# A change to a kernel

A Trainium2 kernel in raw Bass. Each change is traced through the code before it is run; then its result is given, and at the end why.

## The inputs

From the reference program:

~~~python
kernel_name = 'mk_gnn_ffn_d1_gnn_r8_df4d04'
~~~

The reference program's inputs, by name, type and shape:

~~~text
x: float32 [12500, 256]
src: int32 [200000]
dst: int32 [200000]
L0_gnn_W1: float32 [256, 256]
L0_gnn_b1: float32 [256]
L0_gnn_W2: float32 [256, 256]
L0_gnn_b2: float32 [256]
L0_gnn_W3: float32 [256, 256]
L0_gnn_b3: float32 [256]
L0_ffn_W_gat: float32 [256, 16]
L0_ffn_att_src: float32 [4, 4]
L0_ffn_att_dst: float32 [4, 4]
L0_ffn_b_gat: float32 [16]
L0_ffn_ln_gamma: float32 [16]
L0_ffn_ln_beta: float32 [16]
L0_ffn_W1: float32 [4, 256, 512]
L0_ffn_b1: float32 [4, 512]
L0_ffn_W2: float32 [4, 512, 256]
L0_ffn_b2: float32 [4, 256]
L0_ffn_edge_index: int32 [2, 131072]
~~~

## The kernel

This version passes the check below. Parts that the changes do not touch are left out, as marked.

~~~python
from contextlib import ExitStack
import concourse.bass as bass
from concourse import mybir
ALU = mybir.AluOpType
ACT = mybir.ActivationFunctionType
F32 = mybir.dt.float32
BF16 = mybir.dt.bfloat16
I32 = mybir.dt.int32
AX = mybir.AxisListType
P = 128
U = 16
SRC_BITS = 14
NO_DST = 255
LAPS = 24
LAST = (16, 8, 4)
# ... lines 16 to 21 left out
        self.eng, self.sem, self.n = eng, sem, 0
# ... lines 23 to 26 left out
def build(nc, x, src, dst, gnn_w, gnn_b, w_gat, att_src, att_dst, b_gat, ln_gamma, ln_beta,
# ... lines 28 to 40 left out
    C1 = -(-E1 // (4 * P)) * 4
    E1P = P * C1
    REST1 = E1 - (P - 1) * C1
    COLS2 = E2 // P
    PAIRS = NB // 2
    assert 4 * LAPS * U + sum(LAST) == C1 and max(LAST) <= U and len(LAST) <= 4 and 0 < REST1 <= C1
    assert E2 == P * COLS2 and COLS2 == 1024
    assert NB % 2 == 0 and N < 1 << SRC_BITS and C1 % SEARCH == 0
# ... lines 49 to 58 left out
    with ExitStack() as ctx:
# ... lines 60 to 62 left out
        def sem(name):
            s = nc.alloc_semaphore(name=name)
            phase_sems.append(s)
            return s
# ... lines 67 to 75 left out
        ps = ctx.enter_context(nc.psum_tensor("ps", [P, 8, 512], F32))
# ... lines 77 to 83 left out
        idx = [sb("idx1", [P, C1], I32), sb("idx2", [P, COLS2], I32)]
        keep1 = sb("keep_within_node", [P, C1])
# ... lines 86 to 132 left out
        s_c, s_iota = sem("constants_ready"), sem("iota_done")
# ... lines 134 to 485 left out
        def order_and_normalise(src_ap, dst_ap):
# ... lines 487 to 491 left out
            C, CK = C1, 2048
# ... lines 493 to 546 left out
            with nc.Block() as block:
# ... lines 548 to 563 left out
                def _(pool):
# ... lines 565 to 572 left out
                    nc.gpsimd.affine_select(out=lower[:], in_=lower[:], compare_op=ALU.is_gt, fill=0.0,
                                            base=0, pattern=[[1, P]], channel_multiplier=-1).then_inc(s_c, 1)
# ... lines 575 to 588 left out
                def _(dve):
# ... lines 590 to 599 left out
                    dve.wait_ge(s_c, 1)
# ... lines 601 to 612 left out
                def _(pe):
                    pe.wait_ge(s_c, 1)
# ... lines 615 to 772 left out
                    link(nc.vector.tensor_scalar(has, cnt, 1.0, None, ALU.min))
                    link(nc.vector.tensor_tensor(t, begin, cnt, ALU.add))
                    link(nc.vector.tensor_scalar(t, t, -float(E1P + 1), None, ALU.add))
                    link(nc.vector.tensor_tensor(t, t, has, ALU.mult))
                    link(nc.vector.tensor_scalar(t, t, float(E1P), None, ALU.add))
                    link(nc.vector.tensor_copy(take1[:], t))
                @block.tensor
                def _(pe):
                    count_hots(pe, P, HALVES, ps[:, 5, 0:NB], s_hot, s_free, s_cnt)
                    pe.wait_ge(s_cc, 1)
                    nc.tensor.matmul(ps[:, 6, 0:NB], ones[:], cnt, start=True, stop=True)
                    nc.tensor.matmul(ps[:, 6, NB:2 * NB], lower[:], cnt, start=True, stop=True).then_inc(s_pre, 1)
                    pe.wait_ge(s_blk, 1)
                    nc.tensor.matmul(ps[:, 7, 0:NB], up, blocks[:, 0:NB], start=True, stop=False)
                    nc.tensor.matmul(ps[:, 7, 0:NB], wrap, blocks[:, 1:NB + 1], start=False, stop=True).then_inc(s_blkn, 1)
                    for c in range(CHUNKS):
                        b0, b1 = c * PER, (c + 1) * PER
                        pe.wait_ge(s_inn, c + 1)
                        nc.tensor.matmul(ps[:, 7, P + b0:P + b1], up, inside[:, b0:b1], start=True, stop=False)
                        nc.tensor.matmul(ps[:, 7, P + b0:P + b1], wrap, inside[:, b0 + 1:b1 + 1], start=False, stop=True).then_inc(s_innn, 1)
                    pe.wait_ge(s_sh, 1)
                    nc.tensor.transpose(ps[:, 3, 0:P], heads, ident[:])
                    nc.tensor.matmul(ps[:, 4, 0:1], down, last, start=True, stop=True).then_inc(s_shd, 1)
                    pe.wait_ge(s_sh, 2)
                    nc.tensor.matmul(ps[:, 4, 1:2], up, cont, start=True, stop=True).then_inc(s_shd, 1)
                @block.scalar
                def _(act):
                    act.dma_start(dst_dram.rearrange("(p j) s -> p (j s)", p=P), dst_i).then_inc(s_put, 16)
                    for c in range(CHUNKS):
                        sl = tiles_of(c)
                        act.wait_ge(s_ag, c + 1)
                        nc.scalar.activation(rstd[:, sl], mv[:, sl, 1], ACT.Sqrt, bias=eps[:, 0:1]).then_inc(s_sqr, 1)
                        act.wait_ge(s_cc, c + 2)
                        nc.scalar.activation(dinv[:, sl], cnt[:, sl], ACT.Sqrt, bias=ones[:, 0:1]).then_inc(s_sq, 1)
                        act.wait_ge(s_ready, c + 1)
                        for b in range(c * PER + 1, (c + 1) * PER, 2):
                            nc.scalar.activation(acc[:, b * D:(b + 1) * D], acc[:, b * D:(b + 1) * D], ACT.Identity,
                                                 bias=shift[:, b:b + 1], scale=rstd[:, b:b + 1]).then_inc(s_t0[1], 1)
            end_phase()
        order_and_normalise(src, dst)
        wide = U * D
        rows_in = [acc[:, r * wide:(r + 1) * wide].rearrange("p (c f) -> p c f", f=D) for r in range(4)]
        outs = [acc[:, r * wide:(r + 1) * wide].rearrange("p (c f) -> p c f", f=D) for r in (4, 5)]
        outs += [work[:, r * wide:(r + 1) * wide].rearrange("p (c f) -> p c f", f=D) for r in range(2)]
        assert 6 * wide <= NB * D and U * D == 8 * 512
        state = [ps[:, k // 2, (k % 2) * D:(k % 2 + 1) * D] for k in range(U)]
        spare = onehot[:].rearrange("p a u m -> p (a u m)")
        selfs = spare[:, 0:4 * 2 * D].rearrange("p (r a f) -> p r a f", r=4, a=2)
        run_fixed = spare[:, 9 * D:10 * D]
        sums_rows = sums_dram[0:E1P].rearrange("(p c) f -> p c f", p=P)
        pairs4 = [work[:, j * 8 * D:(j + 1) * 8 * D].rearrange("p (r a f) -> p r a f", r=4, a=2) for j in range(4)]
        flat2 = lambda v: v.rearrange("p a f -> p (a f)")
        turn_in, turn_out = spare[:, 12 * D:16 * D], keep1[:, 0:4 * D]
        turn_in, turn_out = (v.rearrange("p (r a f) -> p r a f", r=2, a=2) for v in (turn_in, turn_out))
        folded = gates[:].rearrange("p b e -> p (b e)")[:, 0:2 * KD * HE].rearrange("p (w k e) -> p w k e", w=2, k=KD)
        QUADS = -(-PAIRS // 4)
        HEADS = 7
        assert PAIRS % HEADS == 0
        quad = lambda q: slice(8 * q, min(8 * q + 8, NB))
        s_put = ctx.enter_context(nc.semaphore("first_scores_put"))
        def in_turns(*stages):
            for i in range(PAIRS + max(lag for lag, _ in stages)):
                for lag, body in stages:
                    if 0 <= i - lag < PAIRS:
                        body(i - lag)
        s_row = [ctx.enter_context(nc.semaphore(f"rows_in{r}")) for r in range(4)]
        s_sums = [ctx.enter_context(nc.semaphore(f"node_sums_in{r}")) for r in range(4)]
        s_fixout = ctx.enter_context(nc.semaphore("gnn_fix_rows_out"))
        def layer(l, s_stored=None):
            last = l == 2
            if l == 0:
                second.begin()
            sums_out = outs[0:2] if l == 0 else outs
            S = len(sums_out)
            HELD = 8 if l == 0 else U
            FREE = HELD // 4
            HELD_BY = 2 * FREE
            zst, zt, ust, xin = pairs4
            n_ = f"_l{l}"
            s_out = [sem(f"sums_out{r}" + n_) for r in range(S)]
# ... lines 853 to 858 stand in the diff
            s_xi = [sem(f"x_in{r}" + n_) for r in range(4)]
            s_xt = sem("x_tail_in" + n_)
            if last:
                s_wx, s_lk, s_st, s_ag, s_sqr, s_rs = (sem(c) for c in (
                    "score_weights", "finish_chain", "block_stats", "quad_moments", "quad_std", "quad_scales"))
                s_xn, s_xp, s_xc, s_h, s_hc, s_go = (sem(c) for c in (
                    "normed", "normed_transposed", "normed_t_copied", "heads_done", "heads_copied", "gat_table_out"))
                s_xo = [sem(f"normed_t_out{r}") for r in range(2)]
            tails = [(4 * LAPS + j, j, LAPS, size, 4 * LAPS * U + sum(LAST[:j])) for j, size in enumerate(LAST)]
            groups = lambda size: -(-size // 4)
            copies = 4 * 4 * LAPS + sum(groups(size) for size in LAST)
            row_base = [l * 16 * (U * LAPS + sum(t[3] for t in tails if t[1] == r)) for r in range(4)]
            node_base = [l * 32 * len(range(r, PAIRS, 4)) for r in range(4)]
            final = sums_out[tails[-1][0] % S][:, LAST[-1] - 1]
            chunks_out = [16 * (1 + len(range(r, 4 * LAPS + len(LAST), S))) for r in range(S)]
            def on_scalar(act):
                act.sem_inc(s_free, FREE)
                def put(m, r):
                    nc.scalar.copy(staged[:, r], idx[0][:, bass.ds(m * U, U)]).then_inc(s_stg, 1)
# ... lines 878 to 884 stand in the diff
                        nc.scalar.copy(sums_out[slot][:, 4 * j:4 * j + w].rearrange("p c f -> p (c f)"),
                                       ps[:, b:b + 2].rearrange("p a f -> p (a f)")[:, 0:w * D]).then_inc(s_free, 1)
                for m in range(4):
                    put(m, m)
                with act.Fori(0, LAPS - 1) as g:
                    for r in range(4):
                        copies_of(g * (4 * U) + r * U, r % S, g * (4 // S) + r // S, U)
                        put(g * 4 + (4 + r), r)
                for r in range(4):
                    copies_of((LAPS - 1) * 4 * U + r * U, r % S, (LAPS - 1) * (4 // S) + r // S, U)
                for m, r, uses, size, c in tails:
                    copies_of(c, m % S, m // S, size)
                if last:
                    act.sem_inc(s_zt, 2)
                    act.sem_inc(s_xc, 2)
                    def turned(n):
                        act.wait_ge(s_zp, n + 1)
                        if n >= 4:
                            act.wait_ge(s_y, n - 3)
                        nc.scalar.copy(flat2(zt[:, n % 4]), ps[:, n % 2]).then_inc(s_zt, 1)
                    def std(n):
                        if n % 4 == 3 or n == PAIRS - 1:
                            q = n // 4
                            act.wait_ge(s_ag, q + 1)
                            nc.scalar.activation(rstd[:, quad(q)], mv[:, quad(q), 1], ACT.Sqrt, bias=eps[:, 0:1]).then_inc(s_sqr, 1)
                    def norm(n):
                        act.wait_ge(s_rs, n // 4 + 1)
                        if n >= 2:
                            act.wait_ge(s_xp, n - 1)
                        for a in range(2):
                            b = n * 2 + a
                            ins = nc.scalar.activation(turn_in[:, n % 2, a], acc[:, b * D:(b + 1) * D], ACT.Identity,
                                                       bias=mv[:, b:b + 1, 0], scale=rstd[:, b:b + 1])
                        ins.then_inc(s_xn, 1)
                    def turned_normed(n):
                        act.wait_ge(s_xp, n + 1)
                        if n >= 2:
                            act.wait_ge(s_h, n - 1)
                            act.wait_ge(s_xo[n % 2], 16 * (n // 2))
                        nc.scalar.copy(flat2(turn_out[:, n % 2]), ps[:, 4 + n % 2]).then_inc(s_xc, 1)
                    in_turns((0, turned), (7, std), (12, norm), (14, turned_normed))
                    return
                act.sem_inc(s_zt, 4)
                act.sem_inc(s_u, 4)
                def turned(n, r):
                    act.wait_ge(s_zp, n + 5)
                    act.wait_ge(s_y, n + 1)
                    nc.scalar.copy(flat2(zt[:, r]), ps[:, r]).then_inc(s_zt, 1)
                def activate(n, r):
                    act.wait_ge(s_v, n + 5)
                    nc.scalar.activation(flat2(ust[:, r]), flat2(ust[:, r]), ACT.Gelu_apprx_tanh).then_inc(s_u, 1)
                def keep(n, r):
                    act.wait_ge(s_u, n + 5)
                    for a in range(2):
                        b = n * 2 + a
                        ins = nc.scalar.activation(acc[:, bass.ds(b * D, D)], ust[:, r, a], ACT.Copy,
                                                   scale=dinv[:, bass.ds(b, 1)])
                    ins.then_inc(s_a, 1)
                skewed(act, PAIRS, (0, turned), (4, activate), (5, keep), period=4)
            def on_gpsimd(pool):
                pool.sem_inc(s_c, 4 * U)
                if s_stored is not None:
                    pool.wait_ge(s_stored, 16 * PAIRS)
                def gather(m, r):
                    pool.wait_ge(s_stg, m + 1)
                    pool.sem_inc(s_tick, 1)
                    pool.wait_ge(s_c, m * U + (U + 1))
                    pool.sem_inc(s_tick, 1)
                    for k in range(U):
                        nc.gpsimd.indirect_dma_start(
                            out=rows_in[r][:, k], out_offset=None, in_=table,
                            in_offset=bass.IndirectOffsetOnAxis(ap=staged[:, r, k:k + 1], axis=0),
                        ).then_inc(s_row[r], 16)
                with pool.Fori(0, LAPS) as g:
                    for r in range(4):
                        gather(g * 4 + r, r)
                for m, r, uses, size, c in tails:
                    pool.wait_ge(s_c, m * U + (U + 1))
                    for k in range(size):
                        nc.gpsimd.indirect_dma_start(
                            out=rows_in[r][:, k], out_offset=None, in_=table,
                            in_offset=bass.IndirectOffsetOnAxis(ap=idx[0][:, c + k:c + k + 1], axis=0),
                        ).then_inc(s_row[r], 16)
                for r in range(S):
                    pool.wait_ge(s_out[r], chunks_out[r])
                pool.wait_ge(s_fixd, 1)
                nc.gpsimd.indirect_dma_start(
                    out=sums_dram, out_offset=bass.IndirectOffsetOnAxis(ap=fix_at[:, 0:1], axis=0),
                    in_=run_fixed, in_offset=None, compute_op=ALU.add).then_inc(s_fixout, 16)
                pool.wait_ge(s_fixout, 16 * (l + 1))
                for n in range(PAIRS):
                    if n >= 4:
                        pool.wait_ge(s_sums[n % 4], node_base[n % 4] + 32 * (n // 4))
                    for b in (2 * n, 2 * n + 1):
                        nc.gpsimd.indirect_dma_start(
                            out=acc[:, b * D:(b + 1) * D], out_offset=None, in_=sums_dram,
                            in_offset=bass.IndirectOffsetOnAxis(ap=take1[:, b:b + 1], axis=0)).then_inc(s_sums[n % 4], 16)
                if last:
                    for n in range(PAIRS):
                        pool.wait_ge(s_hc, n + 3)
                        for b in (2 * n, 2 * n + 1):
                            nc.gpsimd.indirect_dma_start(
                                out=first_dram, out_offset=bass.IndirectOffsetOnAxis(ap=put_at[:, b:b + 1], axis=0),
                                in_=HG[:, b, CH:GW], in_offset=None).then_inc(s_put, 16)
            def on_tensor(pe):
                if l == 0:
                    second.on_tensor(pe)
                if not last:
                    pe.sem_inc(s_zp, 4)
                    pe.sem_inc(s_y, 4)
                pe.wait_ge(s_free, FREE + copies)
                nc.tensor.matmul(ps[:, 0, 0:D], carry_from[:], final, start=True, stop=True).then_inc(s_carry, 1)
                if last:
                    pe.wait_ge(s_wx, 1)
                    def turn(n, r):
                        pe.wait_ge(s_z, n + 1)
                        pe.wait_ge(s_zt, n + 1)
                        for a in range(2):
                            for k in range(KD):
                                mm = nc.tensor.transpose(ps[:, r % 2, (a * KD + k) * P:(a * KD + k + 1) * P],
                                                         zst[:, r, a, k * P:(k + 1) * P], ident[:])
                        mm.then_inc(s_zp, 1)
                    def weigh(n, r):
                        pe.wait_ge(s_zt, n + 3)
                        pe.wait_ge(s_v, n + 1)
                        for a in range(2):
                            for k in range(KD):
                                mm = nc.tensor.matmul(ps[:, 2 + r % 2, a * D:(a + 1) * D], zt[:, r, a, k * P:(k + 1) * P],
                                                      gw_sb[:, l, k], start=(k == 0), stop=(k == KD - 1),
                                                      skip_group_check=True)
                        mm.then_inc(s_y, 1)
                    def turn_normed(n, r):
                        pe.wait_ge(s_xn, n + 1)
                        pe.wait_ge(s_xc, n + 1)
                        for a in range(2):
                            for k in range(KD):
                                mm = nc.tensor.transpose(ps[:, 4 + r % 2, (a * KD + k) * P:(a * KD + k + 1) * P],
                                                         turn_in[:, r % 2, a, k * P:(k + 1) * P], ident[:])
                        mm.then_inc(s_xp, 1)
                    def heads(n, r):
                        pe.wait_ge(s_xc, n + 3)
                        pe.wait_ge(s_hc, n + 1)
                        for a in range(2):
                            for k in range(KD):
                                mm = nc.tensor.matmul(ps[:, 6 + r % 2, a * GW:(a + 1) * GW],
                                                      turn_out[:, r % 2, a, k * P:(k + 1) * P], wg_sb[:, k],
                                                      start=(k == 0), stop=(k == KD - 1), skip_group_check=True)
                        mm.then_inc(s_h, 1)
                    skewed(pe, PAIRS, (2, weigh), (0, turn), (15, heads), (13, turn_normed), period=4)
                    return
                def turn(n, r):
                    pe.wait_ge(s_z, n + 1)
                    pe.wait_ge(s_zt, n + 1)
                    for a in range(2):
                        for k in range(KD):
                            mm = nc.tensor.transpose(ps[:, r, (a * KD + k) * P:(a * KD + k + 1) * P],
                                                     zst[:, r, a, k * P:(k + 1) * P], ident[:])
                    mm.then_inc(s_zp, 1)
                def weigh(n, r):
                    pe.wait_ge(s_zt, n + 5)
                    pe.wait_ge(s_v, n + 1)
                    for a in range(2):
                        for k in range(KD):
                            mm = nc.tensor.matmul(ps[:, 4 + r, a * D:(a + 1) * D], zt[:, r, a, k * P:(k + 1) * P],
                                                  gw_sb[:, l, k], start=(k == 0), stop=(k == KD - 1),
                                                  skip_group_check=True)
                    mm.then_inc(s_y, 1)
                skewed(pe, PAIRS, (2, weigh), (0, turn), period=4)
            def on_vector(dve):
                if last:
                    link = Chain(dve, s_lk)
                    for w in range(2):
                        link(nc.vector.tensor_tensor(folded[:, w], wg_sb[:, :, 0:HE],
                                                     row16[:, w].unsqueeze(1).broadcast_to([P, KD, HE]), ALU.mult))
# ... lines 1059 to 1065 stand in the diff
                    dve.wait_ge(s_row[r], uses * (16 * U) + (row_base[r] + 16 * size))
                    for k in range(size):
                        if k % HELD_BY == 0:
                            for j in range(k // 4, min(k + HELD_BY, size + 3) // 4):
                                before_it = held_by[j % FREE]
# ... lines 1071 to 1081 stand in the diff
                    pass
                dve.wait_ge(s_carry, 1)
                nc.vector.tensor_copy(run_fixed, ps[:, 0, 0:D]).then_inc(s_fixd, 1)
                if last:
                    dve.sem_inc(s_v, 2)
                    dve.sem_inc(s_hc, 2)
                    def add(n):
                        r = n % 4
                        if n >= 4:
                            dve.wait_ge(s_zp, n - 3)
                        dve.wait_ge(s_sums[r], node_base[r] + 32 * (n // 4 + 1))
                        dve.wait_ge(s_self[r], 16 * (n // 4 + 1))
                        nc.vector.tensor_tensor(flat2(zst[:, r]), acc[:, n * 2 * D:(n + 1) * 2 * D], flat2(selfs[:, r]),
                                                ALU.add).then_inc(s_z, 1)
                    def bias(n):
                        dve.wait_ge(s_y, n + 1)
                        if n >= 4:
                            dve.wait_ge(s_a, n - 3)
                        for a in range(2):
                            ins = nc.vector.scalar_tensor_tensor(ust[:, n % 4, a], ps[:, 2 + n % 2, a * D:(a + 1) * D],
                                                                 dinv[:, n * 2 + a:n * 2 + a + 1], gb_sb[:, l],
                                                                 ALU.mult, ALU.add)
                        ins.then_inc(s_v, 1)
                    def keep(n):
                        dve.wait_ge(s_v, n + 3)
                        dve.wait_ge(s_xi[n % 4], 16 * (n // 4 + 1))
                        if n == PAIRS - 1:
                            dve.wait_ge(s_xt, 16)
                        nc.vector.tensor_tensor(acc[:, n * 2 * D:(n + 1) * 2 * D], flat2(ust[:, n % 4]), flat2(xin[:, n % 4]),
                                                ALU.add).then_inc(s_a, 1)
                    def stats_of(n):
                        dve.wait_ge(s_a, n + 1)
                        for b in (2 * n, 2 * n + 1):
                            nc.vector.bn_stats(stats[:, b], acc[:, b * D:(b + 1) * D]).then_inc(s_st, 1)
                    def moments_of(n):
                        if n % 4 == 3 or n == PAIRS - 1:
                            dve.wait_ge(s_st, 2 * (n + 1))
                            moments(link, s_ag, quad(n // 4))
                    def scales_of(n):
                        if n % 4 == 3 or n == PAIRS - 1:
                            q = n // 4
                            dve.wait_ge(s_sqr, q + 1)
                            link(nc.vector.reciprocal(rstd[:, quad(q)], rstd[:, quad(q)]))
                            link(nc.vector.scalar_tensor_tensor(mv[:, quad(q), 0], mv[:, quad(q), 0], -1.0, rstd[:, quad(q)],
                                                                ALU.mult, ALU.mult))
                            dve.sem_inc(s_rs, 1)
                    def keep_h(n):
                        dve.wait_ge(s_h, n + 1)
                        nc.vector.tensor_copy(HG[:, n * 2:n * 2 + 2],
                                              ps[:, 6 + n % 2, 0:2 * GW].rearrange("p (a e) -> p a e", a=2)).then_inc(s_hc, 1)
                    in_turns((0, add), (3, bias), (4, keep), (5, stats_of), (6, moments_of), (8, scales_of), (16, keep_h))
                    return
                dve.sem_inc(s_v, 4)
                dve.sem_inc(s_a, 4)
                def add(n, r):
                    dve.wait_ge(s_zp, n + 1)
                    dve.wait_ge(s_sums[r], n * 8 + (node_base[r] + 32 - 8 * r))
                    dve.wait_ge(s_self[r], n * 4 + (16 - 4 * r))
                    nc.vector.tensor_tensor(flat2(zst[:, r]), acc[:, bass.ds(n * 2 * D, 2 * D)], flat2(selfs[:, r]),
                                            ALU.add).then_inc(s_z, 1)
                def bias(n, r):
                    dve.wait_ge(s_y, n + 5)
                    dve.wait_ge(s_a, n + 1)
                    for a in range(2):
                        ins = nc.vector.scalar_tensor_tensor(ust[:, r, a], ps[:, 4 + r, a * D:(a + 1) * D],
                                                             dinv[:, bass.ds(n * 2 + a, 1)], gb_sb[:, l],
                                                             ALU.mult, ALU.add)
                    ins.then_inc(s_v, 1)
                skewed(dve, PAIRS, (0, add), (3, bias), period=4)
                dve.wait_ge(s_v, PAIRS + 4)
            def on_sync(sp):
                if l == 0:
                    second.on_sync(sp)
                for r in range(S):
                    sp.sem_inc(s_out[r], 16)
                def out_chunk(slot, size, c, done):
                    hold(sp, s_free, done)
                    sp.dma_start(sums_rows[:, bass.ds(c, size)], sums_out[slot][:, 0:size]).then_inc(s_out[slot], 16)
                with sp.Fori(0, LAPS) as g:
                    for r in range(4):
                        out_chunk(r % S, U, g * (4 * U) + r * U, g * 16 + (r * 4 + 4 + FREE))
                done = FREE + 16 * LAPS
                for m, r, uses, size, c in tails:
                    done += groups(size)
                    out_chunk(m % S, size, c, done)
# ... lines 1167 to 1213 left out
        after = layer(1, first[5])
# ... lines 1215 to 1280 left out
        SPANS = ((0, 6), (6, 17), (17, 32), (32, PAIRS))
# ... lines 1282 to 1304 left out
        both = acc[:, o:o + 2 * NB * NH].rearrange("p (w b h) -> p w b h", w=2, b=NB)
# ... lines 1306 to 1344 left out
        s_c = sem("edge_chain")
# ... lines 1346 to 1359 left out
        with nc.Block() as block:
# ... lines 1361 to 1592 left out
            def _(dve):
                on_vector(dve)
                link = Chain(dve, s_c)
# ... lines 1596 to 1809 left out
                groups = [route(q) for q in range(len(SPANS))]
                for _ in groups[0]:
                    pass
                for g in range(PAIRS):
# ... lines 1814 to 1836 left out
                    if q + 1 < len(SPANS) and g >= AHEAD[q]:
                        at = g - AHEAD[q]
                        last_turn = g == SPANS[q + 1][0] - 1
                        for _ in range(12 if last_turn else ROUTE_STEPS[at] if at < len(ROUTE_STEPS) else 0):
                            next(groups[q + 1], None)
# ... lines 1842 to 1862 left out
~~~

## The check

Each version is built for the chip and then run in the instruction-level simulator with its race detector on. The run must end, and the outputs must be finite and agree with the reference within bounds. A version can fail by a data race, a semaphore race, a deadlock, NaN or inf, wrong values, a read of memory that it has not written, or a refusal by the build. The simulator fills memory that was never written with NaN and refuses most reads of bytes that still belong to an earlier tile. The race detector takes semaphore waits and drains, with what follows from them, as order. Queue order serves between TensorE's matmuls and transposes, except in the row-tile case below; on another engine it does not order a compute instruction's write after an earlier compute instruction's read, whatever the distance. It also counts as data races, when nothing orders them, two engines on one PSUM bank and 32-partition quadrant, reads included; two matmuls from different row tiles of one tiling mode into one bank and quadrant; and two Pool instructions in which different Q7 cores both read or both write the same 16 partitions, the cores being counted from each operand's start partition. A wait on an engine's compute instruction covers its earlier compute instructions. Most reads of SBUF or PSUM bytes last written under another tensor's name are refused, padding included.

## Change 1, to the kernel above

~~~diff
--- before.py
+++ after.py
@@ -853,6 +853,7 @@
             s_stg, s_tick, s_c, s_free = (sem(c + n_) for c in (
                 "indices_staged", "pool_tick", "columns_summed", "four_copied"))
             s_carry, s_fixd = sem("carries" + n_), sem("fix_done" + n_)
+            s_sum = sem("column_summed" + n_)
             s_self = [sem(f"own_rows_in{r}" + n_) for r in range(4)]
             s_z, s_zp, s_zt, s_y, s_v, s_u, s_a, s_o = (sem(c + n_) for c in (
                 "added", "transposed", "transposed_copied", "weighted", "biased", "activated", "pair_done", "pair_out"))
@@ -878,7 +879,7 @@
                 def copies_of(begun, slot, uses, size):
                     for j in range(groups(size)):
                         w = min(4, size - 4 * j)
-                        act.wait_ge(s_c, begun + (4 * U + 2 + 4 * j + w - (size == LAST[-1] and j == groups(size) - 1)))
+                        act.wait_ge(s_c, begun + (4 * U + 1 + 4 * j + w))
                         if j == 0:
                             act.wait_ge(s_out[slot], uses * 16 + 16)
                         b = 2 * (j % FREE)
@@ -1059,7 +1060,9 @@
                         link(nc.vector.tensor_reduce(wg_sb[:, :, HE + w * NH:HE + (w + 1) * NH],
                                                      folded[:, w].rearrange("p k (h e) -> p k h e", e=NE), AX.X, ALU.add))
                     dve.sem_inc(s_wx, 1)
-                nc.vector.memset(state[HELD - 1], 0.0).then_inc(s_c, 1)
+                nc.vector.memset(state[HELD - 1], 0.0).then_inc(s_sum, 1)
+                dve.wait_ge(s_sum, 1)
+                dve.sem_inc(s_c, 1)
                 between = second.on_vector(dve) if l == 0 else iter(())
                 before, begun, held_by = HELD - 1, 0, [0] * FREE
                 for m, r, uses, size, c in [(m, m % 4, m // 4, U, m * U) for m in range(4 * LAPS)] + tails:
@@ -1071,11 +1074,14 @@
                                 begun += 1
                                 held_by[j % FREE] = begun
                             dve.wait_ge(s_free, FREE + before_it)
-                        dve.wait_ge(s_c, 4 * U + c + k + 1)
+                        if k % 4:
+                            dve.wait_ge(s_sum, c + k + 1)
                         nc.vector.scalar_tensor_tensor(
                             state[k % HELD], state[(k - 1) % HELD if k else before], keep1[:, c + k:c + k + 1], rows_in[r][:, k],
-                            ALU.mult, ALU.add).then_inc(s_c, 1)
+                            ALU.mult, ALU.add).then_inc(s_sum, 1)
                         if k % 4 == 3:
+                            dve.wait_ge(s_sum, c + k + 2)
+                            dve.sem_inc(s_c, 4)
                             next(between, None)
                     before = (size - 1) % HELD
                 for _ in between:
~~~

### Trace

1. The diff, hunk by hunk.
- Hunk 1: a new semaphore `s_sum` per layer, through `sem()`.
- Hunk 2: the ScalarE wait on `s_c` in `copies_of` becomes `begun + 4U + 1 + 4j + w`; it guards the reads of `ps[:, b:b + 2]`.
- Hunk 3: the memset of `state[HELD - 1]` increments `s_sum`; a wait and `dve.sem_inc(s_c, 1)` follow.
- Hunk 4: the column chain increments `s_sum` and waits on it only if `k % 4`; at `k % 4 == 3` it waits for `c + k + 2` and adds 4 to `s_c`. It touches `state` (PSUM banks 0 to 7), `rows_in`, `keep1` and every waiter on `s_c`.

2. Constants. U = 16, 4U = 64, LAPS = 24, C1 = 1536 + 28 = 1564. Tails (m, r, size, c): (96, 0, 16, 1536), (97, 1, 8, 1552), (98, 2, 4, 1560). All sizes are multiples of 4, so w = 4 always, and every chunk ends on a `k % 4 == 3` column. `state[k]` lies in bank k // 2. In layer 0 HELD = 8, FREE = 2, HELD_BY = 4; otherwise 16, 4, 8.

3. Does the chain on `s_sum` still order each read of the previous state? After the memset `s_sum` = 1; after global column i = c + k it is i + 2. The wait `c + k + 1` is met by column i - 1, the writer of `state[(k - 1) % HELD]`. For k % 4 == 0 there is no wait, but the preceding column had k % 4 == 3 and was followed by `dve.wait_ge(s_sum, c + k + 2)`, its own completion. Column 0 follows `dve.wait_ge(s_sum, 1)`. Across chunks: column 15 waits for 17, then column 16 reads `before` = 15 % HELD. Tail 97 ends at column 1559, waits for 1561, and column 1560 reads `state[7]`. One engine increments `s_sum` by 1 in order, and the read-after-write is closed on every column.

4. Values of `s_c`. Pool adds 64 with `pool.sem_inc(s_c, 4 * U)`, VectorE adds 1 and then 4 per group: the VectorE share runs 1, 5, 9, ..., 1565, and the total 65, 69, ..., 1629. Each increment of 4 is a sequencer instruction behind a wait on `s_sum`, so it follows completion of the four columns.

5. The ScalarE wait, first and last trips. `begun` = 0, j = 0: 69, met after columns 0 to 3, which fill `state[0:4]`, banks 0 and 1, with b = 0. j = 3: 81, columns up to 15. Middle, `begun` = 800, j = 1: 873 = 65 + 808, columns up to 807. Last, `begun` = 1560: 1629, the final value. Every threshold is reachable and lands exactly on a step, so nothing hangs here and the copied data is complete.

6. The old threshold disagrees by one: why? It was `4U + 2 + 4j + w`, 70 for the first group. In the old count `s_c` was 65 + columns done, so 70 meant five columns: columns 0 to 3 and column 4. Only the last group of all, with no successor, had the 1 taken off (`size == LAST[-1] and j == groups(size) - 1`). The extra column is the one that reads the group's last state as its carry.

7. Is that read now ordered against the copy? After column 3 VectorE runs `dve.sem_inc(s_c, 4)` and goes on to column 4, whose first input is `state[3]` = `ps[:, 1, D:2 * D]`, bank 1, all 128 partitions. ScalarE, released at 69, waits on `s_out[slot]` for 16, given at once by `sp.sem_inc(s_out[r], 16)`, and then reads `ps[:, 0:2]`, banks 0 and 1.
- Does column 4 wait for the copy? In layer 0, k = 4 meets `k % HELD_BY == 0`: j runs over `range(1, 2)`, `before_it = held_by[1]` = 0, so the wait is `s_free >= 2`. `act.sem_inc(s_free, FREE)` meets that before any copy. Not ordered.
- Does the copy wait for column 4? 69 covers `s_sum` = 5, columns up to 3. Column 4 brings `s_sum` to 6, which ScalarE never observes before this copy. Not ordered.
Two engines read bank 1 on the same quadrants with no order either way. The check counts that as a data race, reads included, and the Trainium skill, "PSUM — Partial Sum Buffer", states that a ScalarE read with a VectorE read of one bank and quadrant raises a collision.

8. How often it recurs. Layer 0, column 8: reads `state[7]`, bank 3; `before_it = held_by[0]` = 1, wait `s_free >= 3`, the copy of group 0 only, while the copy of group 1 (threshold 73) reads banks 2 and 3. In later layers column 4 has no `s_free` wait at all (4 % 8 is not 0). Every group but the last has the same unordered pair. `next(between, None)` sits between the increment and column 4 in layer 0; its body is left out, and layers 1 and 2 have `iter(())` there.

9. Pool's wait, `m * U + (U + 1)`. For m = 4: 81 = 64 + 17, columns 0 to 15 done, so `rows_in[0]` is free. For m = 95: 1537 = 65 + 1472, chunk 91 done. For tail 98: 1585 = 65 + 1520, chunk 94 done, the last user of `rows_in[2]`. All land on steps. For m = 0 to 3 the thresholds are 17, 33, 49, 65; Pool's own 64 meets the first three and 65 needs the memset's increment, as before.

10. Can different increments meet a wait on `s_c`? ScalarE's 69 could be met without Pool's 64 only by a VectorE share of 69; but column 0 waits on `s_row[0]`, filled by gathers that Pool issues after its increment, so the share stays at 1 until the 64 is in. Each threshold has one completing increment.

11. Overwrite of `state` after a copy: the `s_free` waits are unchanged, and column 8 of layer 0 writes `state[0]` after `s_free >= 3`. The tail `pe.wait_ge(s_free, FREE + copies)` still counts 384 + 7 = 391 copies. The new semaphores are three; the total cannot be formed from the printed lines.

12. Weighing. The chain, the Pool waits and the final counts close, with no hang or ambiguous wait. The lowered threshold removes the order between each ScalarE copy and the next column's VectorE read of the same bank, first at column 4 of layer 0 on bank 1, on every schedule. The run should fail there as a PSUM bank data race.

Verdict before the run: it fails with a data race (chance of passing: 4 in 100).

### Result

The version failed with a data race.

~~~text
PsumBankConflict: PSUM bank conflict (core 0): DVE READ(ps) and the earlier Activation READ(ps) both use PSUM bank 1, partitions 0-31, and nothing orders them: the earlier instruction is Activation instruction #69 and engine DVE is only synchronized with Activation instructions through #65.
Prior Instruction I-2242 : ACT TensorCopy wait:S[sums_out0_l0]>=R[Activation_tmp_2239] out=[dt.float32@acc_set+16384:[[25088, 128], [1, 1024]]] in=[dt.float32@ps_set:[[4096, 128], [1, 1024]]]  update:S[four_copied_l0]++1
Current Instruction I-4905 : DVE TensorScalarPtr wait:S[four_copied_l0]>=2 out=[dt.float32@ps_set+1024:[[4096, 128], [1, 256]]] in=[dt.float32@ps_set+768:[[4096, 128], [1, 256]], dt.float32@keep_within_node_set+4:[[1564, 128], [1, 1]], dt.float32@acc_set+1024:[[25088, 128], [1, 256]]] op0=AluOpType.mult reverse0=False op1=AluOpType.add reverse1=False apply_transpose=False is_tensor_scalar_addr=False is_scalar_tensor_tensor=True is_tensor_tensor_scan=False negate_second_output=False  update:S[column_summed_l0]++1
~~~

## Trying a fix

Step 7 found it: ACT's copy of `ps[:, 0:2]` (I-2242) and column 4's DVE read of `state[3]` (I-4905) meet unordered on bank 1. ScalarE must again await the following column, except after the last group; `s_sum` counts it, while `s_c` steps by fours.

~~~diff
--- before.py
+++ after.py
@@ -880,5 +880,5 @@
                     for j in range(groups(size)):
                         w = min(4, size - 4 * j)
-                        act.wait_ge(s_c, begun + (4 * U + 1 + 4 * j + w))
+                        act.wait_ge(s_sum, begun + (2 + 4 * j + w - (size == LAST[-1] and j == groups(size) - 1)))
                         if j == 0:
                             act.wait_ge(s_out[slot], uses * 16 + 16)
~~~

Column i brings `s_sum` to i + 2, so the first copy waits for 6, which is column 4; the last waits for 1565, the final value. Column 4 has no wait on that copy, so no cycle arises. Every column waits for its predecessor, so later increments follow the counted ones. `s_c` keeps its steps of four for Pool. The remaining risk is a fault on `s_c` that the early stop hid; passing is likely. Chance of passing: 88 in 100.

The patched version passed the check.

The run confirms the repaired order; it was not run on a chip. The patch cures the fault: ScalarE again waits for the group's successor column. It gives up ScalarE's use of `s_c`, whose fours serve only Pool's waits in the printed lines. "must again await the following column" is too strong: column 4 could instead wait for the copy. In layer 0 "so no cycle arises" also rests on `next(between, None)`, which runs before column 4 and whose body is left out; the patched run ended, so it closes no cycle there.

## Why change 1 failed

The rule, two engines on one PSUM bank and quadrant with reads included, is in the check and the message. Before the change, the threshold of 70 held the copy until column 4 had completed. The Trainium skill, "PSUM — Partial Sum Buffer", agrees that overlapping ScalarE and VectorE reads raise a collision and mostly return wrong data, so a chip could do both where they overlap (not run).

The trace in hindsight. Step 7 decided it, after step 6 explained the old threshold of 70; the message confirms its column, state, bank and wait. In step 7, "given at once" passes over `second.on_sync(sp)`, left out, which SP runs before `sp.sem_inc(s_out[r], 16)` in layer 0. The left-out body of `next(between, None)` is noted only in step 8; the result shows that it gives no order between the copy and column 4. The counts of step 9 can be checked in full from the printed gathers and waits. The recurrences of step 8 were not shown by the failing run, which stopped at the first; the patched version, which passed, covers them by the same count on `s_sum`. The last sentence of step 10 is too broad: nothing printed orders Pool's 64 against VectorE's first 1, so either can be the one that brings `s_c` to Pool's 65; that wait needs both.

To carry over. When a semaphore that releases a ScalarE copy out of PSUM is re-counted or batched, list which instructions of other engines next touch those banks and quadrants, reads included, and check that each is ordered against the copy: the release follows its completion, or it waits for the copy. An odd extra 1 in the old threshold, waived for the last group only, can mark such a reader.
